# A change to a kernel

A Trainium2 kernel in Tile for eight cores. Each change is traced through the code before it is run; then its result is given, and at the end why.

## The inputs

From the reference program:

~~~python
kernel_name = 'mk_adj_resnorm_d2_adj_r2_68d674'
_drawn_inputs = setup_float32
def setup_float32(seed: int=0):
    np.random.seed(seed)
    _w = jnp.asarray
    def _rec_inputs():
        import jax
        import jax.numpy as jnp
        _gk = jax.random.key(0)
        x = -0.000929 + 1 * jax.random.normal(jax.random.fold_in(_gk, 1), (8192, 64), jnp.float32)
        _a = jax.random.bernoulli(jax.random.fold_in(_gk, 2), 0.000488281, (8192, 8192))
        _a = jnp.logical_or(_a, jnp.swapaxes(_a, -1, -2))
        _a = jnp.logical_or(_a, jnp.eye(8192, dtype=bool))
        _af = _a.astype(jnp.float32)
        adj = _af
        return (x, adj)
    x, adj = _rec_inputs()
    def _L0_gnn_setup():
        import jax, jax.numpy as jnp
        import numpy as np
        N = 8192
        D_IN = 64
        D_OUT = 64
        EDGE_P = 0.002
        key = jax.random.key(0)
        kx, ka, kw = jax.random.split(key, 3)
        X = jax.random.normal(kx, (N, D_IN), dtype=jnp.float32)
        adj = (jax.random.uniform(ka, (N, N)) < EDGE_P).astype(jnp.float32)
        W = jax.random.normal(kw, (D_OUT, 2 * D_IN), dtype=jnp.float32) * (1.0 / np.sqrt(2 * D_IN))
        return {'X': X, 'adj': adj, 'W': W}
    _L0_gnn_all = _L0_gnn_setup()
    _L0_gnn_in = {k: v for k, v in _L0_gnn_all.items() if k in ('W',)}
    del _L0_gnn_all
    def _L1_gnn_setup():
        import jax, jax.numpy as jnp
        import numpy as np
        N = 8192
        IN_C = 64
        OUT_C = 64
        key = jax.random.key(0)
        k1, k2, k3 = jax.random.split(key, 3)
        x = jax.random.normal(k1, (N, IN_C), dtype=jnp.float32)
        adj = jax.random.uniform(k2, (N, N), dtype=jnp.float32)
        scale = jnp.sqrt(6.0 / (IN_C + OUT_C))
        weight = jax.random.uniform(k3, (IN_C, OUT_C), dtype=jnp.float32, minval=-scale, maxval=scale)
        return {'x': x, 'adj': adj, 'weight': weight}
    _L1_gnn_all = _L1_gnn_setup()
    _L1_gnn_in = {k: v for k, v in _L1_gnn_all.items() if k in ('weight',)}
    del _L1_gnn_all
    return {'x': x, 'adj': adj, 'L0_gnn_W': _L0_gnn_in['W'], 'L1_gnn_weight': _L1_gnn_in['weight']}
def setup_float32(seed=0):
    import zlib
    import numpy as np
    out = dict(_drawn_inputs(seed))
    spreads = {}
    factors = {}
    for name, (base, spread) in spreads.items():
        noise = np.random.default_rng([zlib.crc32(name.encode()), seed]).standard_normal(out[name].shape)
        drawn = base * np.exp(spread * noise) if base else spread * noise
        out[name] = jnp.asarray(drawn.astype(out[name].dtype))
    for name, factor in factors.items():
        out[name] = (out[name] * factor).astype(out[name].dtype)
    return out
def setup_inputs():
    return {k: jnp.asarray(v).astype(jnp.bfloat16) for k, v in setup_float32(0).items()}
~~~

## The kernel

This version passes the check below.

~~~python
from contextlib import ExitStack
from concourse import bass, mybir
from concourse.libnrt import PhysicalAddress
from concourse.masks import make_identity
from concourse.replica_groups import get_dma_mask_from_physical, logical_to_physical_core_id
BF = mybir.dt.bfloat16
F32 = mybir.dt.float32
ALU = mybir.AluOpType
ACTF = mybir.ActivationFunctionType
ET = mybir.EngineType
N, D, R = 8192, 64, 8
NT = 8
NCH = 64
EPS = 1e-5
GROUPS = [list(range(8))]
def input_shard_spec():
    return {}
def kernel(tc, ins, outs):
    nc = tc.nc
    x, adj, W, Wg = ins["x"], ins["adj"], ins["L0_gnn_W"], ins["L1_gnn_weight"]
    out = outs[0]
    pid = nc.gpsimd.partition_id()
    with ExitStack() as st:
        big = st.enter_context(tc.sbuf_pool(name="big", bufs=1))
        shr = st.enter_context(tc.sbuf_pool(name="shr", bufs=1))
        work = st.enter_context(tc.sbuf_pool(name="work", bufs=2))
        stage = st.enter_context(tc.sbuf_pool(name="stage", bufs=7))
        pT = st.enter_context(tc.psum_pool(name="pT", bufs=2))
        pL = st.enter_context(tc.psum_pool(name="pL", bufs=2))
        pM = st.enter_context(tc.psum_pool(name="pM", bufs=2))
        pA = st.enter_context(tc.psum_pool(name="pA", bufs=1))
        xs = shr.tile([128, R, NT * D], BF, name="xs", tag="s0")
        sT = shr.tile([128, R, 4, 128], BF, name="sT", tag="s1")
        wsb = big.tile([D, 2 * D], BF, name="wsb")
        wg = big.tile([D, D], BF, name="wg")
        at = [big.tile([128, 32, 128, 2], BF, name=f"at{t}") for t in range(NT)]
        ident = big.tile([128, 128], BF, name="ident")
        identf = big.tile([128, 128], F32, name="identf")
        ye = big.tile([128, NCH, 66], BF, name="ye")
        wt = big.tile([128, 2, 2 * D], BF, name="wt")
        wcc = big.tile([D, D], BF, name="wcc")
        xm = big.tile([128, NT, D], BF, name="xm")
        sx = big.tile([128, 4, 128], BF, name="sx")
        xw1 = big.tile([128, NT, D], F32, name="xw1")
        x1 = big.tile([128, NT, 2, D], BF, name="x1")
        zm = [big.tile([128, 1, D], BF, name=f"zm{t}") for t in range(NT)]
        ym = big.tile([128, NT, D], BF, name="ym")
        epst = big.tile([128, 1], F32, name="epst")
        with tc.manual_schedule(engines={ET.PE, ET.SP, ET.DVE, ET.Activation, ET.Pool}):
            xv = x[:, :].rearrange("(g r kp t) f -> g kp r (t f)", g=4, r=R, t=NT)
            for g in range(4):
                nc.sync.dma_start(out=xs[32 * g:32 * g + 32, :, :], in_=xv[g])
            pid_sp = nc.sync.partition_id()
            nc.vector.memset(epst[:], EPS)
            warm = work.tile([128, 1], F32, name="warm")
            nc.scalar.activation(warm[:], epst[:], ACTF.Sqrt)
            pieces = {}
            def rows_of(t, ib):
                rows = adj[bass.ds(pid_sp * 256 + 2048 * ib, 256), :]
                return rows.rearrange("(kp t) (g c) -> t g kp c", t=NT, g=4)[t]
            SPLIT = {t: ((0, 4), (4, 8)) for t in range(NT - 1)}
            SPLIT[NT - 1] = ((0, 4), (4, 6), (6, 8))
            def load(t):
                for h, (r0, r1) in enumerate(SPLIT[t]):
                    for ib in range(4):
                        w = (r1 - r0) * 256
                        s = stage.tile([128, w], BF, name=f"stg{w}", bufs=7 if w == 1024 else 8)
                        nc.sync.dma_start(out=s[:], in_=rows_of(t, ib)[:, :, r0 * 256:r1 * 256])
                        if (t, h, ib) == (0, 0, 1):
                            nc.sync.dma_start(out=wsb[:], in_=W[:, :])
                        if (t, h, ib) == (0, 1, 1):
                            nc.sync.dma_start(out=wg[:], in_=Wg[:, :])
                        pieces[t, h, ib] = s
            def flip(t, ib, h):
                s = pieces[t, h, ib]
                r0, r1 = SPLIT[t][h]
                nr = r1 - r0
                iv = s[:].bitcast(F32).rearrange("p (r k b) -> p r b k", r=nr, b=4)
                of = at[t][:, r0 * 4:r1 * 4, :, :].rearrange("p a i two -> p a (i two)").bitcast(F32)
                ov = of[:, :, ib * 32:(ib + 1) * 32].rearrange("p (r b) i -> p r b i", b=4)
                nc.vector.transpose(ov, iv)
            for t in range(NT):
                load(t)
            make_identity(nc, ident[:])
            nc.gpsimd.tensor_copy(identf[:], ident[:])
            nc.gpsimd.memset(ye[:, :, 64:66], 1.0)
            cen = work.tile([D, D], F32, name="cen")
            nc.vector.tensor_scalar(cen[:], ident[0:D, 0:D], 1.0 / D, None, op0=ALU.subtract)
            def xtr(r2):
                pt = pT.tile([128, 8, 128], BF, name="pt")
                for k in range(8):
                    nc.tensor.transpose(pt[:, k, :], xs[:, r2 * 2 + k // 4, (k % 4) * 128:(k % 4 + 1) * 128], ident[:])
                eng = nc.vector.tensor_copy if r2 in (1, 2) else nc.scalar.copy
                eng(sT[:, r2 * 2:r2 * 2 + 2, :, :].rearrange("p r q k -> p (r q) k"), pt[:])
            def ymm(r2):
                for r in range(2 * r2, 2 * r2 + 2):
                    py = pM.tile([128, 8, D], F32, name="pm")
                    for k in range(4):
                        nc.tensor.matmul(py[:, 2 * k:2 * k + 2, :], lhsT=sT[:, r, k, :], rhs=wt[:, 1, :], start=True, stop=True)
                    nc.scalar.copy(ye[:, r * 8:r * 8 + 8, 0:D], py[:])
            xtr(0)
            flip(0, 0, 0)
            nc.vector.memset(wt[:], 0.0)
            xtr(1)
            flip(0, 1, 0)
            pw3 = pM.tile([128, 2 * D], BF, name="pm")
            for h in range(2):
                for w in range(2):
                    nc.tensor.transpose(pw3[h * D:(h + 1) * D, w * D:(w + 1) * D], wsb[:, w * D:(w + 1) * D], ident[0:D, 0:D])
            for w in (1, 0):
                for h in range(2):
                    nc.vector.tensor_copy(wt[h * D:(h + 1) * D, w, h * D:(h + 1) * D], pw3[h * D:(h + 1) * D, w * D:(w + 1) * D])
            wf = work.tile([D, D], F32, name="wf")
            wtc = work.tile([D, D], F32, name="wtc")
            xtr(2)
            xtr(3)
            nc.scalar.copy(wf[:], wg[:])
            ymm(0)
            ymm(1)
            ymm(2)
            ymm(3)
            nc.gpsimd.tensor_copy(sx[:].rearrange("p q k -> p (q k)"),
                                  sT[:].rearrange("p r q k -> p r (q k)")[:, bass.ds(pid, 1), :].rearrange("p a k -> p (a k)"))
            nc.gpsimd.tensor_copy(xm[:].rearrange("p t f -> p (t f)"),
                                  xs[:, bass.ds(pid, 1), :].rearrange("p a k -> p (a k)"))
            def xw1_mm():
                py = pM.tile([128, 8, D], F32, name="pm")
                for k in range(4):
                    nc.tensor.matmul(py[:, 2 * k:2 * k + 2, :], lhsT=sx[:, k, :], rhs=wt[:, 0, :], start=True, stop=True)
                nc.scalar.copy(xw1[:], py[:])
            def wcc_a():
                pw = pM.tile([128, 128], F32, name="pm")
                nc.tensor.matmul(pw[0:D, 0:D], lhsT=wf[:], rhs=cen[:], start=True, stop=True)
                nc.scalar.copy(wtc[:], pw[0:D, 0:D])
            def wcc_b():
                pw2 = pM.tile([128, 128], F32, name="pm")
                nc.tensor.matmul(pw2[0:D, 0:D], lhsT=wtc[:], rhs=cen[:], start=True, stop=True)
                nc.scalar.copy(wcc[:], pw2[0:D, 0:D])
            zall = shr.tile([128, R, NT, D], BF, name="zall", tag="s0")
            yall = shr.tile([128, 2, R, 4 * D], BF, name="yall", tag="s1")
            nc.gpsimd.memset(yall[:], 0.0)
            def lhs(t, r, tau):
                return at[t][:, r * 4 + tau // 2, :, tau % 2]
            pas, us = {}, {}
            def l1(t, rs):
                if t not in pas:
                    pas[t] = pL.tile([128, 256], F32, name="pa")
                for r in rs:
                    for tau in range(NT):
                        nc.tensor.matmul(pas[t][:, 0:65], lhsT=lhs(t, r, tau), rhs=ye[:, r * 8 + tau, 0:65],
                                         start=(r == 0 and tau == 0), stop=(r == R - 1 and tau == NT - 1))
            def keep_warm(t, n):
                for _ in range(n):
                    nc.tensor.matmul(pas[t][:, 128:192], lhsT=ident[:], rhs=ident[:, 0:D], start=False, stop=False,
                                     skip_group_check=True)
            def postA(t, fast=False):
                pa = pas[t]
                deg = work.tile([128, 1], F32, name="deg")
                nc.vector.tensor_scalar(deg[:], pa[:, 64:65], 1.0, None, op0=ALU.max)
                nc.vector.reciprocal(deg[:], deg[:])
                h = work.tile([128, D], F32, name="h")
                nc.vector.scalar_tensor_tensor(h[:], pa[:, 0:D], deg[:], xw1[:, t, :], op0=ALU.mult, op1=ALU.add)
                u = work.tile([128, D], F32, name="u")
                rstd = work.tile([128, 1], F32, name="rstd")
                nc.vector.scalar_tensor_tensor(u[:], h[:], 0.0, xm[:, t, :], op0=ALU.max, op1=ALU.add)
                mv = work.tile([128, 2], F32, name="mv")
                if fast:
                    st6 = work.tile([128, 6], F32, name="st6")
                    nc.vector.bn_stats(st6[:], u[:])
                    nc.vector.bn_aggr(mv[:], st6[:])
                us[t] = (u, mv, rstd)
            def post_tr(t, fast=False):
                u, mv, rstd = us[t]
                pt = pM.tile([128, 128], F32, name="pm")
                nc.tensor.transpose(pt[0:D, :], u[:], identf[:])
                uT = work.tile([D, 128], BF, name="uT")
                if fast:
                    nc.scalar.copy(uT[:], pt[0:D, :])
                    nc.scalar.activation(rstd[:], mv[:, 1:2], ACTF.Sqrt, bias=epst[:], scale=1.0)
                else:
                    junk = work.tile([128, D], F32, name="junk")
                    nc.scalar.activation(junk[:], u[:], ACTF.Identity, scale=-1.0 / D, accum_out=mv[:, 0:1])
                    junk = work.tile([128, D], F32, name="junk")
                    nc.scalar.activation(junk[:], u[:], ACTF.Square, bias=mv[:, 0:1], accum_out=mv[:, 1:2])
                    nc.scalar.activation(rstd[:], mv[:, 1:2], ACTF.Sqrt, bias=epst[:], scale=1.0 / D)
                    nc.scalar.copy(uT[:], pt[0:D, :])
                us[t] += (uT,)
            def post_mm(t):
                u, mv, rstd, uT = us[t]
                pz = pM.tile([128, D], F32, name="pm")
                nc.tensor.matmul(pz[:], lhsT=uT[:], rhs=wcc[:], start=True, stop=True)
                us[t] += (pz,)
            def postB(t, fast=False):
                u, mv, rstd, uT, pz = us[t]
                nc.vector.reciprocal(rstd[:], rstd[:])
                if fast:
                    nc.vector.tensor_scalar(zm[t][:, 0, :], pz[:], rstd[:], None, op0=ALU.mult)
                else:
                    nc.scalar.activation(zm[t][:, 0, :], pz[:], ACTF.Copy, scale=rstd[:])
            def post_x1(t, fast=False):
                u, mv, rstd, uT, pz = us[t]
                x1f = work.tile([128, D], F32, name="x1f")
                nc.gpsimd.tensor_scalar(x1f[:], u[:], mv[:, 0:1], rstd[:],
                                        op0=ALU.subtract if fast else ALU.add, op1=ALU.mult)
                nc.gpsimd.tensor_copy(x1[:, t, 0, :], x1f[:])
                nc.gpsimd.tensor_tensor(x1[:, t, 1, :], x1f[:], x1[:, t, 0, :], op=ALU.subtract)
            acc = [pA.tile([128, 2, D], F32, name=f"acc{g}") for g in range(2)]
            acc += [pT.tile([128, 2, D], F32, name="pt") for g in range(2)]
            started = [False] * 4
            left = {(t, tau, r) for t in range(NT) for tau in range(NT) for r in range(R)}
            def l2(units):
                for t, tau, r in units:
                    left.remove((t, tau, r))
                    g = t // 2
                    done = not any(q[0] // 2 == g for q in left)
                    nc.tensor.matmul(acc[g][:, t % 2, :], lhsT=lhs(t, r, tau), rhs=zall[:, r, tau, :],
                                     start=not started[g], stop=done, skip_group_check=True)
                    started[g] = True
            def l2_x1(t):
                g = t // 2
                for k in range(2):
                    nc.tensor.matmul(acc[g][:, t % 2, :], lhsT=ident[:], rhs=x1[:, t, k, :], start=not started[g], stop=False,
                                     skip_group_check=True)
                    started[g] = True
            def avail(tmax, taumax):
                return sorted((q for q in left if q[0] <= tmax and q[1] <= taumax), key=lambda q: (q[1], q[0], q[2]))
            with tc.collective(replica_groups=GROUPS, shared_outs=[zall[:], yall[:]], sems=NT + 2) as cc:
                def send(dst, src, k):
                    inc = cc.remote_dma_broadcast_einops(dst, src, remote_sem=cc.sems[k], repeat="R p t f -> S p R t f")
                    cc.wait_inc(cc.sems[k], inc, acquire=[dst])
                def send_z(t):
                    send(zall[:, :, t:t + 1, :], zm[t][:], t)
                L = NT - 1
                flip(0, 2, 0)
                flip(0, 3, 0)
                l1(0, range(4))
                wcc_a()
                for ib in range(4):
                    flip(0, ib, 1)
                l1(0, range(4, 8))
                wcc_b()
                xw1_mm()
                for t in range(1, NT):
                    p = t - 1
                    l2(avail(p, p - 1)[:48 if t > 4 else 32])
                    flip(t, 0, 0)
                    flip(t, 1, 0)
                    if t < 4:
                        flip(t, 2, 0)
                        flip(t, 3, 0)
                    postA(p)
                    post_tr(p)
                    l2(avail(p, p - 1)[:16])
                    post_mm(p)
                    if t < 4:
                        flip(t, 0, 1)
                        flip(t, 1, 1)
                    else:
                        flip(t, 2, 0)
                        flip(t, 3, 0)
                    postB(p)
                    send_z(p)
                    post_x1(p)
                    l2(avail(p, p - 1))
                    l1(t, range(*SPLIT[t][0]))
                    if t < L:
                        keep_warm(t, 20)
                    if t >= 4:
                        flip(t, 0, 1)
                        flip(t, 1, 1)
                    flip(t, 2, 1)
                    flip(t, 3, 1)
                    l2_x1(p)
                    if t == L:
                        l1(t, range(*SPLIT[t][1]))
                        for ib in range(4):
                            flip(t, ib, 2)
                        l2(avail(p, p)[:14])
                    l1(t, range(*SPLIT[t][-1]))
                postA(L, True)
                fill = avail(L, L - 1)
                l2(fill[:37])
                post_tr(L, True)
                l2(fill[37:54])
                post_mm(L)
                postB(L, True)
                send_z(L)
                post_x1(L, True)
                l2(fill[54:])
                sq = work.tile([128, 6, D], F32, name="sq")
                st = work.tile([128, 2, 6], F32, name="st")
                var = [work.tile([128, 4, 2], F32, name=f"var{g}") for g in range(2)]
                rs = [work.tile([128, 4], F32, name=f"rs{g}") for g in range(2)]
                def squares(k):
                    for q in range(2):
                        nc.scalar.activation(sq[:, 2 * (k - k // 3) + q, :], acc[k][:, q, :], ACTF.Square, scale=D ** -0.5,
                                             accum_out=var[k // 2][:, 2 * (k % 2) + q, 1:2])
                def stats(k):
                    for q in range(2):
                        nc.vector.bn_stats(st[:, q, :], acc[k][:, q, :])
                    for q in range(2):
                        nc.vector.bn_aggr(var[k // 2][:, 2 * (k % 2) + q, :], st[:, q, :])
                def inv(g):
                    nc.scalar.activation(rs[g][:], var[g][:, :, 1], ACTF.Sqrt, bias=epst[:], scale=1.0)
                    nc.vector.reciprocal(rs[g][:], rs[g][:])
                def scale(k):
                    g, o = k // 2, 2 * (k % 2)
                    nc.vector.tensor_tensor(ym[:, 2 * k:2 * k + 2, :], acc[k][:],
                                            rs[g][:, o:o + 2].unsqueeze(2).to_broadcast([128, 2, D]), op=ALU.mult)
                def to_rank0(g):
                    for arm in tc.SwitchCoreId([ET.Pool], n=256):
                        rank = arm.logical % 8
                        root = logical_to_physical_core_id(arm.logical - rank, arm.node_id_4, trn_type="TRN2")
                        pa = PhysicalAddress.from_phys(root)
                        mask = get_dma_mask_from_physical(int(arm) % 128, root)
                        cc.remote_dma(yall[:, g, rank, :], ym[:, 4 * g:4 * g + 4, :].rearrange("p t f -> p (t f)"),
                                      remote_sem=cc.sems[NT + g], pid=pa.pnc, routing_id=pa.rid, dma_engine_mask=mask)
                        if rank == 0:
                            inc = 0
                            for q in range(8):
                                ps = logical_to_physical_core_id(arm.logical + q, arm.node_id_4, trn_type="TRN2")
                                inc += bin(get_dma_mask_from_physical(ps, root)).count("1")
                            cc.wait_inc(cc.sems[NT + g], inc, acquire=[yall[:, g]])
                l2(avail(1, L))
                squares(0)
                l2(avail(3, L))
                squares(1)
                inv(0)
                l2_x1(L)
                l2(avail(5, L))
                scale(0)
                scale(1)
                l2(avail(7, L))
                stats(2)
                squares(3)
                to_rank0(0)
                inv(1)
                scale(2)
                scale(3)
                to_rank0(1)
            ov = out[:, :].rearrange("(g r kp t) f -> g kp r (t f)", g=4, r=R, t=NT)
            for h in range(2):
                for g in range(4):
                    (nc.sync if g % 2 == 0 else nc.scalar).dma_start(
                        out=ov[g][:, :, h * 256:(h + 1) * 256],
                        in_=yall[32 * g:32 * g + 32, h, :, :])
~~~

## The check

Each version is built for the chip and then run in the instruction-level simulator with its race detector on. The run must end, and the outputs must be finite and agree with the reference within bounds. A version can fail by a data race, a semaphore race, a deadlock, NaN or inf, wrong values, a read of memory that it has not written, or a refusal by the build. The simulator fills memory that was never written with NaN and refuses most reads of bytes that still belong to an earlier tile. Tile gives a tile its slot at its first write; tiles of one tag take their slots in the order in which the code first writes them, while other ready work may be reordered; a deadlock over slots is found when the kernel is built.

## Change 1, to the kernel above

~~~diff
--- before.py
+++ after.py
@@ -118,11 +118,11 @@
             ymm(0)
             ymm(1)
             ymm(2)
-            ymm(3)
-            nc.gpsimd.tensor_copy(sx[:].rearrange("p q k -> p (q k)"),
-                                  sT[:].rearrange("p r q k -> p r (q k)")[:, bass.ds(pid, 1), :].rearrange("p a k -> p (a k)"))
-            nc.gpsimd.tensor_copy(xm[:].rearrange("p t f -> p (t f)"),
-                                  xs[:, bass.ds(pid, 1), :].rearrange("p a k -> p (a k)"))
+            def own_rows():
+                nc.gpsimd.tensor_copy(sx[:].rearrange("p q k -> p (q k)"),
+                                      sT[:].rearrange("p r q k -> p r (q k)")[:, bass.ds(pid, 1), :].rearrange("p a k -> p (a k)"))
+                nc.gpsimd.tensor_copy(xm[:].rearrange("p t f -> p (t f)"),
+                                      xs[:, bass.ds(pid, 1), :].rearrange("p a k -> p (a k)"))
             def xw1_mm():
                 py = pM.tile([128, 8, D], F32, name="pm")
                 for k in range(4):
@@ -136,9 +136,6 @@
                 pw2 = pM.tile([128, 128], F32, name="pm")
                 nc.tensor.matmul(pw2[0:D, 0:D], lhsT=wtc[:], rhs=cen[:], start=True, stop=True)
                 nc.scalar.copy(wcc[:], pw2[0:D, 0:D])
-            zall = shr.tile([128, R, NT, D], BF, name="zall", tag="s0")
-            yall = shr.tile([128, 2, R, 4 * D], BF, name="yall", tag="s1")
-            nc.gpsimd.memset(yall[:], 0.0)
             def lhs(t, r, tau):
                 return at[t][:, r * 4 + tau // 2, :, tau % 2]
             pas, us = {}, {}
@@ -149,6 +146,19 @@
                     for tau in range(NT):
                         nc.tensor.matmul(pas[t][:, 0:65], lhsT=lhs(t, r, tau), rhs=ye[:, r * 8 + tau, 0:65],
                                          start=(r == 0 and tau == 0), stop=(r == R - 1 and tau == NT - 1))
+            flip(0, 2, 0)
+            flip(0, 3, 0)
+            l1(0, range(4))
+            ymm(3)
+            own_rows()
+            wcc_a()
+            for ib in range(4):
+                flip(0, ib, 1)
+            l1(0, range(4, 8))
+            wcc_b()
+            zall = shr.tile([128, R, NT, D], BF, name="zall", tag="s0")
+            yall = shr.tile([128, 2, R, 4 * D], BF, name="yall", tag="s1")
+            nc.gpsimd.memset(yall[:], 0.0)
             def keep_warm(t, n):
                 for _ in range(n):
                     nc.tensor.matmul(pas[t][:, 128:192], lhsT=ident[:], rhs=ident[:, 0:D], start=False, stop=False,
@@ -231,14 +241,6 @@
                 def send_z(t):
                     send(zall[:, :, t:t + 1, :], zm[t][:], t)
                 L = NT - 1
-                flip(0, 2, 0)
-                flip(0, 3, 0)
-                l1(0, range(4))
-                wcc_a()
-                for ib in range(4):
-                    flip(0, ib, 1)
-                l1(0, range(4, 8))
-                wcc_b()
                 xw1_mm()
                 for t in range(1, NT):
                     p = t - 1
@@ -248,13 +250,17 @@
                     if t < 4:
                         flip(t, 2, 0)
                         flip(t, 3, 0)
+                    if t == 1:
+                        flip(t, 0, 1)
+                        flip(t, 1, 1)
                     postA(p)
                     post_tr(p)
                     l2(avail(p, p - 1)[:16])
                     post_mm(p)
                     if t < 4:
-                        flip(t, 0, 1)
-                        flip(t, 1, 1)
+                        if t > 1:
+                            flip(t, 0, 1)
+                            flip(t, 1, 1)
                     else:
                         flip(t, 2, 0)
                         flip(t, 3, 0)
~~~

### Trace

1. The diff, hunk by hunk.
 - Hunk 1: `ymm(3)` leaves its place after `ymm(2)`. The two Pool copies into `sx` and `xm` are wrapped in `own_rows()`.
 - Hunk 2: the `zall` and `yall` tile calls (pool `shr`, tags s0 and s1) and the `yall` memset leave their place after `wcc_b`'s definition.
 - Hunk 3: after `l1` is defined, these are issued in turn: two flips, `l1(0, range(4))`, `ymm(3)`, `own_rows()`, `wcc_a()`, four flips, `l1(0, range(4, 8))`, `wcc_b()`. Then come `zall`, `yall` and the memset. This touches `at[0]`, `pas[0]` (pool pL), tag `pm`, `ye`, `sx`, `xm`, `wtc` and `wcc`.
 - Hunk 4: the same flips, `l1(0, ...)` and `wcc_*` calls leave the collective body. `xw1_mm()` stays.
 - Hunk 5: at t=1, `flip(1, 0, 1)` and `flip(1, 1, 1)` come before `postA(0)`. The later branch skips them for t=1 only.

2. Names. Does any call precede its definition? `flip`, `ymm`, `own_rows`, `wcc_a`, `wcc_b`, `lhs`, `pas, us = {}, {}` and `l1` all stand above the new call block. `keep_warm`, `postA` and `l2` are defined later and used later still. `L = NT - 1` is first used in the t loop, below its assignment. `zall` and `yall` exist before `tc.collective(... shared_outs=[zall[:], yall[:]])`. The build sees no undefined name.

3. `ye` coverage. `l1(0, range(4))` reads `ye[:, r * 8 + tau, 0:65]` for r=0..3, chunks 0 to 31. `ymm(r2)` writes r = 2·r2 and 2·r2+1, eight chunks each, so `ymm(0)` covers chunks 0–15 and `ymm(1)` 16–31. Column 64 comes from `nc.gpsimd.memset(ye[:, :, 64:66], 1.0)`, much earlier. `l1(0, range(4, 8))` reads chunks 32–63: `ymm(2)` wrote 32–47 and `ymm(3)` 48–63, and `ymm(3)` now stands between the two `l1` calls. Every chunk is traced as written before it is read, so Tile has a read-after-write edge to enforce. No NaN enters this way.

4. `sT` and tag s1. `yall` reuses the slot of `sT`, and its first write is the memset. The readers of `sT` are the `ymm` matmuls and `own_rows`. Is any reader now after that memset? `ymm(3)` and `own_rows()` both stand above it in the new block. `xw1_mm` reads `sx`, not `sT`. The slot release therefore has all its readers ahead of it: PE for `ymm(3)` and Pool for the copy. Both tiles are 8192 bytes per partition (8·4·128·2 and 2·8·256·2). No stale read follows.

5. `xs` and tag s0. `zall` has its first write inside the collective. The readers of `xs` are the `xtr` transposes and `own_rows`' second copy, both before the collective is entered. `bass.ds(pid, 1)` uses `pid` from the kernel's top, unchanged. `xm` is first read in `postA(0)` and `sx` in `xw1_mm()`, both after `own_rows()`. The order on Pool is `own_rows`, memset, then collective work, as before the change.

6. Could a peer write into `yall` or `zall` too early? The readiness exchange belongs to `tc.collective`, whose internals are not printed. What the page shows is that the memset and every `sT`/`xs` reader are traced before entry, and the shared tiles passed are the same. Moving core-local matmuls ahead of entry takes nothing out of that list. The first remote write is `send_z(0)`, still inside the t=1 trip, with its `cc.wait_inc(..., acquire=[dst])` unaltered. No wait or increment was removed with the moved blocks.

7. PSUM. `l1(0, ...)` opens a group in `pas[0]` with `start=(r == 0 and tau == 0)`, and now eight `ymm(3)` matmuls with `start=True` run before the group is finished. Does their flag clear the bits of `pas[0]`? The Trainium skill's PSUM page says that first_mm clears the written bits of one whole 2 KiB bank on the quadrants written, and of that bank only. `pas[0]` is in pool pL and `py` in pool pM. `py` is 8·64·4 = 2048 bytes, one whole bank, and PSUM tiles are padded to a bank. The banks differ, so r=0..3 sums survive. `wcc_a` already sat between the halves of this group, also in pM.

8. Tag `pm`, two slots. The order of first writes is: `pw3`, six `py` from `ymm(0)` to `ymm(2)`, two from `ymm(3)`, `pw`, `pw2`, then `xw1_mm`'s `py`. Each is drained by one ACT copy right after its matmuls (`pw3` by DVE copies). `ymm(3)`'s first tile waits for the copy of r=4, which waits only for PE work already queued. `pw2` waits for the second `ymm(3)` copy and, as an operand, for `wtc`. ACT holds nothing that needs later PE work. No cycle forms here.

9. DVE and the `stg1024` ring, seven slots. Pieces load on SP in the order (t, h, ib), so piece index is 8t + 4h + ib for t<7, and piece k needs piece k−7 flipped. DVE flips now run 0,1 | 2,3 | 4..7 | at t=1: 8,9,10,11, then 12,13, then `postA(0)`, later 14,15. The sequence of flips is unchanged; only `postA(0)` moved behind 12 and 13. Piece 13 needs piece 6 released, already flipped in the block before. Pieces 14 and 15 need 7 and 8. For t=2 and t=3 the guard `if t > 1` keeps both flips in the old place. For t=4..7 the else branch does `flip(t, 2, 0)` and `flip(t, 3, 0)`, and the later `t >= 4` lines do halves 0 and 1. Each piece is flipped exactly once: at t=1, h=1 gets ib 0,1 early and ib 2,3 before `l1(1, range(4, 8))`.

10. Can PE and DVE lock over the moved flips? `post_tr(0)` waits for `u` from `postA(0)`, behind flips 12 and 13, which wait for DMAs alone, since `at[1]` has no earlier reader. `postA(0)` waits for `pas[0]` (PE `l1(0, 4..8)`) and `xw1` (ACT after `xw1_mm`). PE reaches both without needing any DVE instruction after `flip(0, 3, 1)`. Pool's memset waits for `ymm(3)`, which sits behind `l1(0, range(4))` and flips 0 to 3; none of these needs Pool work later than `own_rows`. The chain ends at loads.

11. Operand legality. `own_rows` keeps SBUF to SBUF copies on Pool. No new operand or dtype appears, and no tile grows. `wcc` is first read in `post_mm(0)`, after `wcc_b()`.

12. Weighing. All moved reads have their writers ahead, the arithmetic order within each accumulation is unchanged, and the ring order stays monotone. The riskiest new access is the `yall` memset over the slot of `sT`, now that `ymm(3)` has moved late; it is closed by `ymm(3)` and `own_rows()` standing above `nc.gpsimd.memset(yall[:], 0.0)`. What stays unseen is the entry code of the collective. The forecast is a pass.

Verdict before the run: it passes the check (chance of passing: 92 in 100).

### Result

The version passed the check.

## Why change 1 passed

A near version deadlocked:

~~~text
concourse.bass_interp.DeadlockException: Deadlock detected!
Tile zall_399 (needed by I-406, InstRemoteDMABroadcastHostgenTriggerAnt from kernel.py::226) is waiting for a slot of tag 's0' of pool 'shr' (bufs=1); all of that tag's slots are held by xs_120.
Tile yall_400 (needed by I-406, InstRemoteDMABroadcastHostgenTriggerAnt from kernel.py::226) is waiting for a slot of tag 's1' of pool 'shr' (bufs=1); all of that tag's slots are held by sT_121.
[cut]
~~~

From that version to this one:

~~~diff
--- before.py
+++ after.py
@@ -137,6 +137,4 @@
                 nc.tensor.matmul(pw2[0:D, 0:D], lhsT=wtc[:], rhs=cen[:], start=True, stop=True)
                 nc.scalar.copy(wcc[:], pw2[0:D, 0:D])
-            zall = shr.tile([128, R, NT, D], BF, name="zall", tag="s0")
-            yall = shr.tile([128, 2, R, 4 * D], BF, name="yall", tag="s1")
             def lhs(t, r, tau):
                 return at[t][:, r * 4 + tau // 2, :, tau % 2]
@@ -149,4 +147,17 @@
                         nc.tensor.matmul(pas[t][:, 0:65], lhsT=lhs(t, r, tau), rhs=ye[:, r * 8 + tau, 0:65],
                                          start=(r == 0 and tau == 0), stop=(r == R - 1 and tau == NT - 1))
+            flip(0, 2, 0)
+            flip(0, 3, 0)
+            l1(0, range(4))
+            ymm(3)
+            own_rows()
+            wcc_a()
+            for ib in range(4):
+                flip(0, ib, 1)
+            l1(0, range(4, 8))
+            wcc_b()
+            zall = shr.tile([128, R, NT, D], BF, name="zall", tag="s0")
+            yall = shr.tile([128, 2, R, 4 * D], BF, name="yall", tag="s1")
+            nc.gpsimd.memset(yall[:], 0.0)
             def keep_warm(t, n):
                 for _ in range(n):
@@ -231,15 +242,4 @@
                     send(zall[:, :, t:t + 1, :], zm[t][:], t)
                 L = NT - 1
-                flip(0, 2, 0)
-                flip(0, 3, 0)
-                l1(0, range(4))
-                ymm(3)
-                own_rows()
-                nc.gpsimd.memset(yall[:], 0.0)
-                wcc_a()
-                for ib in range(4):
-                    flip(0, ib, 1)
-                l1(0, range(4, 8))
-                wcc_b()
                 xw1_mm()
                 for t in range(1, NT):
~~~

The easiest place to break was the entry `with tc.collective(replica_groups=GROUPS, shared_outs=[zall[:], yall[:]], ...)`. `zall` and `yall` take the only slots of tags s0 and s1 (`bufs=1`), which `xs` and `sT` hold until their last readers are done. Those last readers are `own_rows()` for `xs`, and `ymm(3)` and `own_rows()` for `sT`.

The passing version writes both calls before the `with`, so both slots can be freed before the entry asks for them.

The near version called `ymm(3)`, `own_rows()` and the `yall` memset inside the body. Its message says `zall_399` and `yall_400` are needed by `I-406`, a remote broadcast trigger from `kernel.py::226`. Counting back from the hunk that starts at 231 with `send(zall...)`, that line is the `with` itself. The trigger therefore needs slots held by `xs_120` and `sT_121`, whose last readers come later in the manually scheduled body.

The rule, from the message: shared outputs need their slots at collective entry, before any send. That the trigger tells peers the buffers are ready is likely, not shown. Moving the `tile()` calls down cures nothing by itself, since Tile gives no slot at the call.

On a chip. No chip run of this version is shown, and a pass in the simulator leaves that open.

The trace in hindsight. The forecast was right. Steps 5 and 6 decided it: every reader of `xs` and `sT` is traced before entry. Yet step 6 asked about early peer writes and step 12 ranked the `yall` memset riskiest; the build deadlock of both tags at entry was not asked.

Step 5, "`zall` has its first write inside the collective", holds for the data, which `send_z` first writes, but not for the slot: the message shows the `with` line already needs it.

Step 9, "later `t >= 4` lines do halves 0 and 1", is false: `flip(t, 0, 1)` and `flip(t, 1, 1)` are ib 0 and 1 of half 1.

Step 6 rested on the unseen entry code. The pass settles that doubt for the simulator only.

To carry over. When work is moved across a `tc.collective` entry in a manually scheduled kernel, check that no reader of tiles whose slots the `shared_outs` tiles reuse is held behind the `with`, because the entry itself needs those slots.
